# A change to a kernel

A Trainium2 kernel in Tile for eight cores. Each change is traced through the code before it is run; then its result is given, and at the end why.

## The reference

~~~python
import numpy as np
import jax
import jax.numpy as jnp
def _softmax(x, axis=-1):
    return jax.nn.softmax(x, axis=axis)
def _gelu(x):
    return jax.nn.gelu(x, approximate=True)
def _silu(x):
    return jax.nn.silu(x)
def _sigmoid(x):
    return jax.nn.sigmoid(x)
def _layernorm(x, axis=-1, eps=1e-05):
    m = jnp.mean(x, axis=axis, keepdims=True)
    v = jnp.var(x, axis=axis, keepdims=True)
    return (x - m) / jnp.sqrt(v + eps)
def _scatter_add(tgt, idx, src, axis=0):
    return tgt.at[idx].add(src)
def _segment_sum(src, seg, n):
    return jax.ops.segment_sum(src, seg, n)
kernel_name = 'mk_sandwich_d1_jaxref_r8_e9c993'
def setup_float32(seed: int=0):
    np.random.seed(seed)
    _w = jnp.asarray
    def _L0_attn_setup():
        import jax, jax.numpy as jnp
        import numpy as np
        B, T, C = (2, 256, 128)
        LAT = 32
        N_HEAD = 16
        HEAD_DIM = C // N_HEAD
        SCALE = 1.0 / np.sqrt(HEAD_DIM).astype(np.float32)
        key = jax.random.key(0)
        ks = jax.random.split(key, 9)
        s_in = 0.02
        return {'x': jax.random.normal(ks[0], (B, T, C), dtype=jnp.float32), 'wq_lat': jax.random.normal(ks[1], (C, LAT), dtype=jnp.float32) * s_in, 'wk_lat': jax.random.normal(ks[2], (C, LAT), dtype=jnp.float32) * s_in, 'wv_lat': jax.random.normal(ks[3], (C, LAT), dtype=jnp.float32) * s_in, 'wq_heads': jax.random.normal(ks[4], (LAT, C), dtype=jnp.float32) * s_in, 'wk_heads': jax.random.normal(ks[5], (LAT, C), dtype=jnp.float32) * s_in, 'wv_heads': jax.random.normal(ks[6], (LAT, C), dtype=jnp.float32) * s_in, 'w_proj': jax.random.normal(ks[7], (C, C), dtype=jnp.float32) * s_in, 'b_proj': jnp.zeros((C,), dtype=jnp.float32)}
    _L0_attn_in = _L0_attn_setup()
    def _L0_ffn_setup():
        import jax, jax.numpy as jnp
        import numpy as np
        D = 128
        E = 12
        HS = 2 * D
        HR = 3 * D
        TAU = 1.5
        def _geglu(h):
            a, g = jnp.split(h, 2, axis=-1)
            return a * jax.nn.gelu(g, approximate=False)
        key = jax.random.key(0)
        ks = jax.random.split(key, 12)
        def xavier(k, shape):
            fan_in, fan_out = (shape[-2], shape[-1])
            lim = jnp.sqrt(6.0 / (fan_in + fan_out))
            return jax.random.uniform(k, shape, jnp.float32, -lim, lim)
        x = jax.random.normal(ks[0], (2, 128, D), jnp.float32)
        Ws1 = xavier(ks[1], (D, 2 * HS))
        bs1 = jnp.zeros((2 * HS,), jnp.float32)
        Ws2 = xavier(ks[2], (HS, D))
        bs2 = jnp.zeros((D,), jnp.float32)
        We1 = xavier(ks[3], (E, D, 2 * HR))
        be1 = jnp.zeros((E, 2 * HR), jnp.float32)
        We2 = xavier(ks[4], (E, HR, D))
        be2 = jnp.zeros((E, D), jnp.float32)
        Wr = xavier(ks[5], (D, E))
        br = jnp.zeros((E,), jnp.float32)
        return {'x': x, 'Ws1': Ws1, 'bs1': bs1, 'Ws2': Ws2, 'bs2': bs2, 'We1': We1, 'be1': be1, 'We2': We2, 'be2': be2, 'Wr': Wr, 'br': br}
    _L0_ffn_in = _L0_ffn_setup()
    _d = {'L0_attn_x': _L0_attn_in['x'], 'L0_attn_wq_lat': _L0_attn_in['wq_lat'], 'L0_attn_wk_lat': _L0_attn_in['wk_lat'], 'L0_attn_wv_lat': _L0_attn_in['wv_lat'], 'L0_attn_wq_heads': _L0_attn_in['wq_heads'], 'L0_attn_wk_heads': _L0_attn_in['wk_heads'], 'L0_attn_wv_heads': _L0_attn_in['wv_heads'], 'L0_attn_w_proj': _L0_attn_in['w_proj'], 'L0_attn_b_proj': _L0_attn_in['b_proj'], 'L0_ffn_Ws1': _L0_ffn_in['Ws1'], 'L0_ffn_bs1': _L0_ffn_in['bs1'], 'L0_ffn_Ws2': _L0_ffn_in['Ws2'], 'L0_ffn_bs2': _L0_ffn_in['bs2'], 'L0_ffn_We1': _L0_ffn_in['We1'], 'L0_ffn_be1': _L0_ffn_in['be1'], 'L0_ffn_We2': _L0_ffn_in['We2'], 'L0_ffn_be2': _L0_ffn_in['be2'], 'L0_ffn_Wr': _L0_ffn_in['Wr'], 'L0_ffn_br': _L0_ffn_in['br']}
    _x0 = _d['L0_attn_x']
    _d['L0_attn_x'] = jax.random.normal(jax.random.fold_in(jax.random.key(0), 1), (16, 512, 128), dtype=_x0.dtype)
    del _x0
    return _d
def reference_float32(L0_attn_x, L0_attn_wq_lat, L0_attn_wk_lat, L0_attn_wv_lat, L0_attn_wq_heads, L0_attn_wk_heads, L0_attn_wv_heads, L0_attn_w_proj, L0_attn_b_proj, L0_ffn_Ws1, L0_ffn_bs1, L0_ffn_Ws2, L0_ffn_bs2, L0_ffn_We1, L0_ffn_be1, L0_ffn_We2, L0_ffn_be2, L0_ffn_Wr, L0_ffn_br):
    def _L0_attn_ref(x, wq_lat, wk_lat, wv_lat, wq_heads, wk_heads, wv_heads, w_proj, b_proj):
        import jax, jax.numpy as jnp
        import numpy as np
        B, T, C = (2, 256, 128)
        LAT = 32
        N_HEAD = 16
        HEAD_DIM = C // N_HEAD
        SCALE = 1.0 / np.sqrt(HEAD_DIM).astype(np.float32)
        Bx, Tx, Cx = x.shape
        q = x @ wq_lat @ wq_heads
        k = x @ wk_lat @ wk_heads
        v = x @ wv_lat @ wv_heads
        q = q.reshape(Bx, Tx, N_HEAD, HEAD_DIM).transpose(0, 2, 1, 3)
        k = k.reshape(Bx, Tx, N_HEAD, HEAD_DIM).transpose(0, 2, 1, 3)
        v = v.reshape(Bx, Tx, N_HEAD, HEAD_DIM).transpose(0, 2, 1, 3)
        att = jnp.einsum('bhqd,bhkd->bhqk', q, k) * SCALE
        causal = jnp.tril(jnp.ones((Tx, Tx), dtype=bool))
        att = jnp.where(causal[None, None], att, -jnp.inf)
        att = jax.nn.softmax(att, axis=-1)
        y = jnp.einsum('bhqk,bhkd->bhqd', att, v)
        y = y.transpose(0, 2, 1, 3).reshape(Bx, Tx, Cx)
        return y @ w_proj + b_proj
    def _L0_ffn_ref(x, Ws1, bs1, Ws2, bs2, We1, be1, We2, be2, Wr, br):
        import jax, jax.numpy as jnp
        import numpy as np
        D = 128
        E = 12
        HS = 2 * D
        HR = 3 * D
        TAU = 1.5
        def _geglu(h):
            a, g = jnp.split(h, 2, axis=-1)
            return a * jax.nn.gelu(g, approximate=False)
        B, T, Dm = x.shape
        xf = x.reshape(-1, Dm)
        ys = _geglu(xf @ Ws1 + bs1) @ Ws2 + bs2
        logits = (xf @ Wr + br) / TAU
        top_val, top_idx = jax.lax.top_k(logits, 2)
        top_w = jax.nn.softmax(top_val, axis=-1)
        onehot = jax.nn.one_hot(top_idx, E, dtype=x.dtype)
        w = jnp.einsum('nke,nk->ne', onehot, top_w)
        h = jnp.einsum('nd,edh->enh', xf, We1) + be1[:, None, :]
        act = _geglu(h)
        yE = jnp.einsum('enh,ehd->end', act, We2) + be2[:, None, :]
        yr = jnp.einsum('end,ne->nd', yE, w)
        return (ys + yr).reshape(B, T, Dm)
    x = L0_attn_x
    x = x + _layernorm(_L0_attn_ref(_layernorm(x, axis=-1), L0_attn_wq_lat, L0_attn_wk_lat, L0_attn_wv_lat, L0_attn_wq_heads, L0_attn_wk_heads, L0_attn_wv_heads, L0_attn_w_proj, L0_attn_b_proj), axis=-1)
    x = x + _layernorm(_L0_ffn_ref(_layernorm(x, axis=-1), L0_ffn_Ws1, L0_ffn_bs1, L0_ffn_Ws2, L0_ffn_bs2, L0_ffn_We1, L0_ffn_be1, L0_ffn_We2, L0_ffn_be2, L0_ffn_Wr, L0_ffn_br), axis=-1)
    return x
_drawn_inputs = setup_float32
def setup_float32(seed=0):
    import zlib
    import numpy as np
    out = dict(_drawn_inputs(seed))
    spreads = {'L0_attn_b_proj': (0.0, 0.1),
     'L0_ffn_bs1': (0.0, 0.1),
     'L0_ffn_bs2': (0.0, 0.1),
     'L0_ffn_be1': (0.0, 0.1),
     'L0_ffn_be2': (0.0, 0.1),
     'L0_ffn_br': (0.0, 0.1)}
    factors = {'L0_attn_wq_lat': 8.0,
     'L0_attn_wk_lat': 8.0,
     'L0_attn_wv_lat': 4.041,
     'L0_attn_wq_heads': 8.0,
     'L0_attn_wk_heads': 8.0,
     'L0_attn_wv_heads': 3.88,
     'L0_attn_w_proj': 3.796}
    for name, (base, spread) in spreads.items():
        noise = np.random.default_rng([zlib.crc32(name.encode()), seed]).standard_normal(out[name].shape)
        drawn = base * np.exp(spread * noise) if base else spread * noise
        out[name] = jnp.asarray(drawn.astype(out[name].dtype))
    for name, factor in factors.items():
        out[name] = (out[name] * factor).astype(out[name].dtype)
    return out
def setup_inputs():
    return {k: jnp.asarray(v).astype(jnp.bfloat16) for k, v in setup_float32(0).items()}
def reference(**inputs):
    out = reference_float32(**{k: v.astype(jnp.float32) for k, v in inputs.items()})
    return jax.tree.map(lambda v: v.astype(jnp.bfloat16), out)
~~~

## The kernel

This version passes the check below. Parts that the changes do not touch are left out, as marked.

~~~python
from concourse.libnrt import PhysicalAddress, get_dma_mask_from_physical, logical_to_physical_core_id
import math
import concourse.bass as bass
import concourse.tile as tile
from concourse import mybir
BF = mybir.dt.bfloat16
F16 = mybir.dt.float16
F32 = mybir.dt.float32
U32 = mybir.dt.uint32
I16 = mybir.dt.int16
ACTF = mybir.ActivationFunctionType
ALU = mybir.AluOpType
AX = mybir.AxisListType
LIM = 1e26
RD = 4
NS = 1024
WIN = [min(512, NS // (r + 1)) for r in range(12)]
CAP = [320, 216, 170, 160, 148, 128, 112, 96, 88, 80, 72, 64]
ES = 768 + 384
ET = mybir.EngineType
def input_shard_spec():
    return {"L0_attn_x": (("core_a", "core_b", "hbm"), None, None)}
def kernel(tc, ins, outs):
    nc = tc.nc
    out = outs[0]
    V, G, S, T = nc.vector, nc.gpsimd, nc.scalar, nc.tensor
    SC = 1.0 / (8.0 ** 0.5)
    EPS = 1e-5
    with tc.sbuf_pool(name="const", bufs=1) as cp, tc.sbuf_pool(name="work", bufs=2) as wp, \
            tc.sbuf_pool(name="pp", bufs=6) as ppool, \
            tc.psum_pool(name="ps_m", bufs=2) as ps_m:
        cm_s, cm_y = tc.psum_pool(name="ps_s", bufs=2), tc.psum_pool(name="ps_y", bufs=1)
        ps_s, ps_y = cm_s.__enter__(), cm_y.__enter__()
        S.preload_act_table_set("natural_log_exp_and_others")
        x = cp.tile([128, 8, 128], BF, name="x")
        lat = cp.tile([128, 96], BF, name="lat")
        hd, hdv = cp.tile([64, 128], BF, name="hd"), cp.tile([32, 128], BF, name="hdv")
        hds = [hd, hd, hdv]
        xin = lambda b: ins["L0_attn_x"][b, :, :].rearrange("(h p t) c -> p h (t c)", h=2, t=2)
        xh = lambda b: x[:, 4 * b:4 * b + 4, :].rearrange("p (h t) c -> p h (t c)", h=2)
        nc.sync.dma_start(out=xh(0)[:, 0], in_=xin(0)[:, 0])
        ld = lambda e, i, n: (e.dma_start(out=lat[:, 32 * i:32 * i + 32], in_=ins[f"L0_attn_w{n}_lat"][:, :]),
                              e.dma_start(out=hd[32 * i:32 * i + 32, :] if i < 2 else hdv[:], in_=ins[f"L0_attn_w{n}_heads"][:, :]))
        ld(nc.scalar, 0, "q")
        ld(nc.sync, 1, "k")
        nc.sync.dma_start(out=xh(0)[:, 1], in_=xin(0)[:, 1])
        ld(nc.sync, 2, "v")
        nc.sync.dma_start(out=xh(1), in_=xin(1))
        wraw2 = cp.tile([128, 128], BF, name="wraw2")
        nc.sync.dma_start(out=wraw2[:], in_=ins["L0_attn_w_proj"][:, :])
        braw = cp.tile([128, 128], BF, name="braw")
        nc.sync.dma_start(out=braw[:], in_=ins["L0_attn_b_proj"][:].rearrange("(o c) -> o c", o=1).broadcast_to([128, 128]))
        wall = cp.tile([128, 12, ES], BF, name="wall")
        wflat = wall[:].rearrange("p e h -> p (e h)")
        wbr = wp.tile([128, 8, 512], BF, name="Pw")[:].rearrange("p a b -> p (a b)")
        wraw, brow = wbr[:, 0:524], wbr[:, 524:1048]
        bra = wp.tile([128, 2, 4, NS], F16, name="Poh", bufs=1)[:].rearrange("p a b c -> p (a b c)").bitcast(BF)
        brs = [bra[:, 2304 * i:2304 * i + 2304] for i in range(3)] + [wp.tile([128, 8, 512], BF, name="Pw")[:].rearrange("p a b -> p (a b)")[:, 0:2304]]
        be = ins["L0_ffn_be1"][:, :].rearrange("(o e) h -> o e h", o=1)
        one = lambda a: a.rearrange("(o c) -> o c", o=1)
        nc.sync.dma_start(out=wraw[0:127, 0:512], in_=ins["L0_ffn_Ws1"][0:127, :])
        nc.sync.dma_start(out=wraw[0:127, 512:524], in_=ins["L0_ffn_Wr"][0:127, :])
        nc.sync.dma_start(out=wraw[127:128, 0:512], in_=one(ins["L0_ffn_bs1"][:]))
        nc.sync.dma_start(out=wraw[127:128, 512:524], in_=one(ins["L0_ffn_br"][:]))
        nc.sync.dma_start(out=wall[127:128, :, 0:768], in_=be)
        ws2 = cp.tile([128, 2, 128], BF, name="ws2")
        nc.sync.dma_start(out=ws2[:], in_=ins["L0_ffn_Ws2"][:, :].rearrange("(k p) d -> p k d", p=128))
        b2 = cp.tile([128, 128], BF, name="b2")
        gT = [cp.tile([128, 512], BF, name=f"gT{b}") for b in range(2)]
        for e in range(0, 12, 3):
            nc.sync.dma_start(out=wall[0:127, e:e + 3, 0:768],
                              in_=ins["L0_ffn_We1"][e:e + 3, 0:127, :].rearrange("e p h -> p e h"))
        identb = cp.tile([128, 128], BF, name="identb")
        ident = cp.tile([128, 128], F16, name="ident")
        ones = cp.tile([128, 128], BF, name="ones")
        tri = cp.tile([128, 128], BF, name="tri")
        mq = cp.tile([128, 8], F32, name="mq")
        epsc = cp.tile([128, 1], F32, name="epsc")
        sums = cp.tile([128, 44], F32, name="sums")
        nhalf = cp.tile([128, 8], F32, name="nhalf")
        onesj = cp.tile([128, 4, 32], BF, name="onesj")
        wpe = cp.tile([128, 128], BF, name="wpe")
        u32 = lambda ap: ap.bitcast(U32)
        vp, xg = [], []
        for b in range(2):
            vp.append(cp.tile([128, 4, 4, 160], BF, name=f"vp{b}"))
            xg.append(cp.tile([128, NS + 512], F16, name=f"xg{b}"))
        man = tc.manual_schedule(engines={ET.PE, ET.Activation, ET.DVE})
        man.__enter__()
        V.memset(onesj[:], 0.0)
        V.memset(wpe[:], 0.0)
        G.memset(ones[:], 1.0)
        G.affine_select(out=identb[:], in_=ones[:], pattern=[[1, 128]], compare_op=ALU.is_equal, fill=0.0, base=0, channel_multiplier=-1)
        V.memset(epsc[:], EPS)
        V.memset(nhalf[:], -0.5)
        for j in range(4):
            V.memset(onesj[:, j, 8 * j:8 * j + 8], 1.0)
        V.memset(vp[0][:], 0.0)
        V.tensor_copy(out=ident[:], in_=identb[:])
        V.tensor_reduce(out=mq[:], in_=identb[:].rearrange("p (i j d) -> p j i d", i=2, j=8), axis=AX.XY, op=ALU.add)
        def warm(n):
            pm = ps_m.tile([128, 2, 128], F32, name="pm", tag="m")
            for _ in range(n):
                T.matmul(pm[:], lhsT=wpe[:], rhs=wpe[:].unsqueeze(1).broadcast_to([128, 2, 128]), start=True, stop=True)
        iota12 = cp.tile([128, 12], F32, name="iota12")
        iota_s = cp.tile([128, NS], F16, name="iota_s")
        info0 = cp.tile([128, 4], F32, name="info0")
        islot = cp.tile([128, 8], F32, name="islot")
        eoff = cp.tile([128, 12], F32, name="eoff")
        every = cp.tile([128, 2, 8, 512], BF, name="every")
        def late_consts():
            for t_ in brs:
                G.memset(u32(t_[96:128]), 0)
            G.memset(u32(b2[:]), 0)
            nc.sync.dma_start(out=b2[0:12, :], in_=ins["L0_ffn_be2"][:, :])
            nc.sync.dma_start(out=b2[12:13, :], in_=one(ins["L0_ffn_bs2"][:]))
            G.memset(u32(brow[96:128]), 0)
            G.affine_select(out=tri[:], in_=ones[:], pattern=[[1, 128]], compare_op=ALU.is_gt, fill=0.0, base=0, channel_multiplier=-1)
            G.iota(iota12[:], pattern=[[1, 12]], base=0, channel_multiplier=0, allow_small_or_imprecise_dtypes=True)
            G.iota(iota_s[:], pattern=[[1, NS]], base=0, channel_multiplier=0, allow_small_or_imprecise_dtypes=True)
            G.iota(islot[:], pattern=[[128, 8]], base=0, channel_multiplier=1, allow_small_or_imprecise_dtypes=True)
            G.iota(info0[:], pattern=[[128, 4]], base=0, channel_multiplier=1, allow_small_or_imprecise_dtypes=True)
            G.iota(eoff[:], pattern=[[ES, 12]], base=0, channel_multiplier=0, allow_small_or_imprecise_dtypes=True)
            brow_load()
            G.memset(nslots[:], float(NS))
            G.memset(ebase[:], math.exp(1 / 1.5))
            G.memset(mone[:], -1.0)
            for r in range(12):
                G.memset(caps[:, r:r + 1], float(CAP[r]))
            for b in range(2):
                G.memset(u32(gT[b][:]), 0)
                G.memset(u32(xg[b][:, NS:]), 0)
            for i, t_ in enumerate(brs):
                nc.sync.dma_start(out=t_[0:127].rearrange("p (e h) -> p e h", e=3), in_=ins["L0_ffn_We1"][3 * i:3 * i + 3, 127:128, :].rearrange("e p h -> p e h").broadcast_to([127, 3, 768]))
            for k in range(3):
                nc.sync.dma_start(out=wall[:, :, 768 + 128 * k:896 + 128 * k], in_=ins["L0_ffn_We2"][:, 128 * k:128 * k + 128, :].rearrange("e p d -> p e d"))
        def brow_load():
            nc.sync.dma_start(out=brow[0:127, 0:512], in_=ins["L0_ffn_Ws1"][127:128, :].broadcast_to([127, 512]))
            nc.sync.dma_start(out=brow[0:127, 512:524], in_=ins["L0_ffn_Wr"][127:128, :].broadcast_to([127, 12]))
        ws1 = cp.tile([128, 524], F16, name="ws1")
        wall16 = wflat.bitcast(F16).rearrange("p (e h) -> p e h", e=12)
        def fold_weights():
            V.tensor_tensor(out=ws1[:], in0=wraw, in1=brow, op=ALU.subtract)
            yield
            for i in range(12):
                V.tensor_tensor(out=wall16[:, i, 0:768], in0=wall[:, i, 0:768], in1=brs[i // 3].rearrange("p (e h) -> p e h", e=3)[:, i % 3], op=ALU.subtract)
                yield
        def drain(g):
            for _ in g:
                pass
        def ln_stats(src, n, tag, act=False):
            st = wp.tile([128, n, 6], F32, name="st", tag="st" + tag)
            mv = wp.tile([128, n, 2], F32, name="mv", tag="mv" + tag)
            rs = wp.tile([128, n], F32, name="rs", tag="rs" + tag)
            for t in range(n):
                V.bn_stats(out=st[:, t, :], in_=src(t))
            for t in range(n):
                V.bn_aggr(out=mv[:, t, :], in_=st[:, t, :])
            if act:
                S.activation(out=rs[:], in_=mv[:, :, 1], func=ACTF.Ln, bias=epsc[:])
                S.activation(out=rs[:], in_=rs[:], func=ACTF.Exp, scale=-0.5)
            else:
                V.tensor_scalar(out=rs[:], in0=mv[:, :, 1], scalar1=EPS, scalar2=None, op0=ALU.add)
                G.tensor_tensor(out=rs[:], in0=rs[:], in1=nhalf[:, 0:n], op=ALU.pow)
            return mv, rs
        def normalized(src, mv, rs, xn, t0, n):
            for t in range(n):
                V.tensor_scalar(out=xn[:, t0 + t, :], in0=src(t), scalar1=mv[:, t, 0:1], scalar2=rs[:, t:t + 1], op0=ALU.subtract, op1=ALU.mult)
        mine = cp.tile([128, 8, 128], BF, name="mine")
        x1 = cp.tile([128, 8, 128], F32, name="x1")
        wqkv = cp.tile([128, 384], F16, name="wqkv")
        def qkv_weights(i0, i1):
            rows = slice(32 * i0, 32 * i1)
            n = 32 * (i1 - i0)
            pt = ps_m.tile([96, 128], BF, name="pm", tag="m")
            T.transpose(pt[0:n], lat[:, rows], identb[:])
            latT = wp.tile([64, 128], BF, name="latT")
            V.tensor_copy(out=latT[0:n], in_=pt[0:n])
            yield
            pw = ps_s.tile([128, 2, 512], F32, name="s_ps") if i0 == 0 else ps_m.tile([128, 1, 512], F32, name="pm", tag="m")
            for i in range(i1 - i0):
                T.matmul(pw[:, i, 0:128], lhsT=latT[32 * i:32 * i + 32, :], rhs=hds[i0 + i][32 * i:32 * i + 32, :], start=True, stop=True, tile_position=(32 * i, 0))
            (S.copy if i0 == 0 else V.tensor_copy)(out=wqkv[:, 128 * i0:128 * i1].rearrange("p (a c) -> p a c", c=128), in_=pw[:, 0:i1 - i0, 0:128])
        def qkv(b, h, st):
            src = lambda t: x[:, 4 * b + 2 * h + t, :]
            first = b + h == 0
            mv, rs = ln_stats(src, 2, "a", act=first)
            yield
            xn = wp.tile([128, 2, 128], F16, name="xna")
            normalized(src, mv, rs, xn, 0, 2)
            yield
            pT = ps_m.tile([128, 2, 128], F16, name="pm", tag="m")
            for t in range(2):
                T.transpose(pT[:, t, :], xn[:, t, :], ident[:])
            xT = wp.tile([128, 256], F16, name="xTa")
            V.tensor_copy(out=xT[:].rearrange("c (p t) -> c p t", t=2), in_=pT[:].rearrange("c t p -> c p t"))
            yield
            if h == 0:
                st["qm"] = wp.tile([128, 8, 512], F16, name="qm")
                st["kT"] = wp.tile([128, 512], F16, name="kT")
            qs = slice(256 * h, 256 * h + 256)
            qm, kT = st["qm"], st["kT"]
            pk = ps_m.tile([128, 512], F32, name="pm", tag="m")
            T.matmul(pk[:, 0:256], lhsT=wqkv[:, 128:256], rhs=xT[:], start=True, stop=True)
            pq = ps_m.tile([128, 512], F32, name="pm", tag="m") if first else pk
            q0 = 0 if first else 256
            T.matmul(pq[:, q0:q0 + 256], lhsT=wqkv[:, 0:128], rhs=xT[:], start=True, stop=True)
            qT = wp.tile([128, 512], F16, name="qT", tag="qT", bufs=3)
            V.tensor_copy(out=kT[:, qs], in_=pk[:, 0:256])
            (S.copy if first else V.tensor_copy)(out=qT[:, 0:256], in_=pq[:, q0:q0 + 256])
            for j in (0, 1, 4, 5, 2, 3, 6, 7):
                V.tensor_scalar(out=qm[:, j, qs], in0=qT[:, 0:256], scalar1=mq[:, j:j + 1], scalar2=None, op0=ALU.mult)
            yield
            pv = ps_m.tile([128, 2, 128], F32, name="pm", tag="m")
            for t in range(2):
                T.matmul(pv[:, t, :], lhsT=xT[:, 128 * t:128 * t + 128], rhs=wqkv[:, 256:384], start=True, stop=True)
            V.tensor_copy(out=vp[b][:, 2 * h:2 * h + 2, :, :].rearrange("p t i (j e) -> p (t i) j e", e=40)[:, :, :, 0:8],
                          in_=pv[:].rearrange("p t (i j d) -> p (t i) j d", i=4, j=4))
        GROUPS = [[(j, 0, 256 * (j % 2), 0, 256) for j in jj] for jj in ((0, 1), (2, 3))]
        GROUPS += [[(j, 1, 128 * j, 128, 128) for j in range(4)]]
        GROUPS += [[(j, kb, 256 * kb, 256, 256) for kb in (0, 1)] for j in range(4)]
        GROUPS += [[(j, 2, 256 * (j % 2), 256, 256) for j in jj] for jj in ((0, 1), (2, 3))]
        GROUPS += [[(j, 3, 128 * j, 384, 128) for j in range(4)]]
        NG, NA = len(GROUPS), 3
        def s_mm(b, st, u):
            segs, sp = GROUPS[u // 2], u % 2
            s_ps = ps_s.tile([128, 2, 512], F32, name="s_ps")
            for (j, kb, co, q0, n) in segs:
                for s in range(2):
                    hs = slice(64 * s, 64 * s + 64)
                    T.matmul(s_ps[:, s, co:co + n], lhsT=st["kT"][hs, 128 * kb:128 * kb + 128],
                             rhs=st["qm"][hs, 4 * sp + j, q0:q0 + n], start=True, stop="MT" not in st, tile_position=(64 * s, 0))
                    if "MT" in st:
                        c = 2 * (4 * sp + j) + s
                        T.matmul(s_ps[:, s, co:co + n], lhsT=identb[:, c:c + 1].broadcast_to([128, 128]), rhs=st["MT"][:, q0:q0 + n], start=False, stop=True)
            st["s", u] = s_ps
        def softexp(b, st, u):
            segs = GROUPS[u // 2]
            P = ppool.tile([128, 2, 512], BF, name="P")
# ... lines 240 to 251 left out
        def pv_mm(b, st, gi, den):
            h = int(gi >= NA)
            if gi in (0, NA) and not den:
                st["YD", h] = ps_y.tile([128, 2, 256], F32, name="YD", tag=f"YD{h}")
# ... lines 256 to 259 left out
            for si, (j, kb, co, q0, n) in enumerate(GROUPS[gi]):
                for i in range(4):
                    lh = onesj[:, j, :] if den else vp[b][:, kb, i, 32 * j:32 * j + 32]
                    T.matmul(dst[32 * i:32 * i + 32, den, q0 - 256 * h:q0 - 256 * h + n], lhsT=lh, rhs=Ps[i % 2][:, i // 2, co:co + n],
                             start=(first and si == 0), stop=(last and si == len(GROUPS[gi]) - 1), tile_position=(0, 32 * i), skip_group_check=True)
        def normalize(b, st, h):
            yd = st["YD", h]
            lnd = wp.tile([128, 256], F32, name="lnd", tag="gel", bufs=3)
            rec = wp.tile([128, 256], F32, name="rec", tag="qT", bufs=3)
            S.activation(out=lnd[:], in_=yd[:, 1, :], func=ACTF.Ln)
            S.activation(out=rec[:], in_=lnd[:], func=ACTF.Exp, scale=-1.0, accum_out=None if "MT" in st else sums[:, 40 + 2 * b + h:41 + 2 * b + h])
            yT = wp.tile([128, 256], F16, name="yT")
            V.tensor_tensor(out=yT[:], in0=yd[:, 0, :], in1=rec[:], op=ALU.mult)
            st["yT", h] = yT
        ebase, mone = cp.tile([128, 4], F32, name="ebase"), cp.tile([128, 4], F32, name="mone")
        okd = cp.tile([128, 44], BF, name="okd")
        okc = cp.tile([1, 68], F32, name="okc")
        caps = cp.tile([1, 12], F32, name="caps")
        nslots = cp.tile([1, 2, 13], F32, name="nslots")
        def check_counts(b, regs):
            n = nslots[:, b]
            G.tensor_copy(out=n[:, 0:12], in_=regs[0:1, 1, :])
            d = wp.tile([1, 12], F32, name="dcount")
            G.tensor_tensor(out=d[:], in0=n[:, 1:13], in1=n[:, 0:12], op=ALU.subtract)
            G.tensor_tensor(out=d[:], in0=d[:], in1=caps[:], op=ALU.subtract)
            G.tensor_scalar(out=okc[:, 44 + 12 * b:56 + 12 * b], in0=d[:], scalar1=0.0, scalar2=128.0, op0=ALU.is_le, op1=ALU.mult)
        def unsafe():
            V.tensor_scalar(out=okd[:], in0=sums[:], scalar1=LIM, scalar2=None, op0=ALU.is_le)
            pz = ps_m.tile([1, 44], F32, name="pm", tag="m")
            T.matmul(pz[:], lhsT=ones[:, 0:1], rhs=okd[:], start=True, stop=True)
            V.tensor_copy(out=okc[:, 0:44], in_=pz[:])
            z = wp.tile([1, 2], F32, name="z")
            V.tensor_reduce(out=z[:, 0:1], in_=okc[:], axis=AX.X, op=ALU.min)
            fl = wp.tile([1, 2], I16, name="fl")
            V.tensor_scalar(out=fl[:, 0:1], in0=z[:, 0:1], scalar1=127.5, scalar2=None, op0=ALU.is_lt)
            return fl
        def everywhere(fl):
            _, v_ = nc.values_load_multi_w_load_instructions(fl[0:1, 0:1], engines=[ET.PE, ET.Activation, ET.DVE, ET.Pool, ET.SP], min_val=0, max_val=1,
                                                             skip_runtime_bounds_check_because="a comparison")
            return v_[0]
        def row_max(b, st):
            st["MT"] = wp.tile([128, 512], BF, name="MT", tag="qT", bufs=3)
            for qb in range(4):
                M = wp.tile([128, 128], BF, name="M", tag="Rv", bufs=1)
                V.memset(M[:], 0.0)
                for u in range(8):
                    s_ps = ps_s.tile([128, 2, 512], F32, name="s_ps")
# ... lines 307 to 309 left out
                    sc = wp.tile([128, 8, 512], BF, name="Pw")[:, 0:4, :].rearrange("p a b -> p (a b)").bitcast(F32).rearrange("p (s k) -> p s k", s=2)
# ... lines 311 to 313 left out
                pt = ps_m.tile([128, 128], BF, name="pm", tag="m")
                T.transpose(pt[:], M[:], identb[:])
                V.tensor_scalar(out=st["MT"][:, 128 * qb:128 * qb + 128], in0=pt[:], scalar1=-1.0, scalar2=None, op0=ALU.mult)
        wproj, bproj = cp.tile([128, 128], F16, name="wproj"), cp.tile([128, 128], F16, name="bproj")
        def center_proj():
            for raw, dst in ((wraw2, wproj), (braw, bproj)):
                m = wp.tile([128, 1], F32, name="cmean", bufs=2)
                V.tensor_reduce(out=m[:], in_=raw[:], axis=AX.X, op=ALU.add)
                V.tensor_scalar(out=m[:], in0=m[:], scalar1=1.0 / 128, scalar2=None, op0=ALU.mult)
                V.tensor_scalar(out=dst[:], in0=raw[:], scalar1=m[:], scalar2=None, op0=ALU.subtract)
        def post(b, st, h):
            yT = st["yT", h]
            pa = ps_m.tile([128, 2, 128], F32, name="pm", tag="m")
# ... lines 327 to 329 left out
            if h == 0:
                st["xn2"] = wp.tile([128, 4, 128], F16, name="xn2")
                st["xT2"] = wp.tile([128, 512], F16, name="xT2")
                st["mx"] = wp.tile([128, 4, 8], F32, name="mx")
                st["ix"] = wp.tile([128, 4, 8], U32, name="ix")
                st["sel2"] = wp.tile([128, 2, 4, 12], F32, name="sel2")
                st["sel"] = wp.tile([128, 4, 12], BF, name="sel")
# ... lines 337 to 348 left out
            pT = ps_m.tile([128, 2, 128], F16, name="pm", tag="m")
# ... lines 350 to 353 left out
            pl = ps_m.tile([128, 2, 12], F32, name="pm", tag="m")
# ... lines 355 to 357 left out
            lg = wp.tile([128, 2, 12], F32, name="lg")
# ... lines 359 to 364 left out
            ixf = wp.tile([128, 2, 2], F32, name="ixf")
# ... lines 366 to 369 left out
        def route(b, st):
            mx, sel2, sel = st["mx"], st["sel2"], st["sel"]
            pc = ps_m.tile([128, 5, 12], F32, name="pm", tag="m")
# ... lines 373 to 375 left out
            cnt = wp.tile([128, 5, 12], F32, name="cnt")
            V.tensor_copy(out=cnt[:], in_=pc[:])
            key = wp.tile([128, 12], F32, name="key")
            V.scalar_tensor_tensor(out=key[:], in0=cnt[:, 4, :], scalar=16.0, in1=iota12[:], op0=ALU.mult, op1=ALU.subtract)
            q12 = [128, 12, 12]
            cm = wp.tile([128, 2, 12, 12], F32, name="cm")
# ... lines 382 to 384 left out
            ro = wp.tile([128, 2, 12], F32, name="ro")
            V.tensor_reduce(out=ro[:], in_=cm[:], axis=AX.X, op=ALU.add)
            posE = wp.tile([128, 4, 12], F32, name="posE")
            V.tensor_tensor(out=posE[:], in0=cnt[:, 0:4, :], in1=ro[:, 1, :].unsqueeze(1).broadcast_to([128, 4, 12]), op=ALU.add)
            pp_ = wp.tile([128, 2, 4, 12], F32, name="pp_")
            V.tensor_tensor(out=pp_[:], in0=sel2[:], in1=posE[:].unsqueeze(1).broadcast_to([128, 2, 4, 12]), op=ALU.mult)
            pos = wp.tile([128, 2, 4], F32, name="pos")
            V.tensor_reduce(out=pos[:], in_=pp_[:], axis=AX.X, op=ALU.add)
            md = wp.tile([128, 3, 4], F32, name="md")
# ... lines 394 to 398 left out
            R = wp.tile([128, 12, 12], F32, name="R")
            V.tensor_tensor(out=R[:], in0=iota12[:].unsqueeze(2).broadcast_to(q12), in1=ro[:, 0, :].unsqueeze(1).broadcast_to(q12), op=ALU.is_equal)
            Rv = wp.tile([128, 2, 12, 12], F32, name="Rv", bufs=1)
            for k in range(2):
                V.tensor_tensor(out=Rv[:, k], in0=R[:], in1=(ro[:, 1, :] if k else eoff[:]).unsqueeze(1).broadcast_to(q12), op=ALU.mult)
            regs = wp.tile([128, 2, 12], F32, name="regs")
            V.tensor_reduce(out=regs[:], in_=Rv[:], axis=AX.X, op=ALU.add)
            ri = wp.tile([128, 2, 16], I16, name="ri")
# ... lines 407 to 410 left out
        def gates(st):
            mx, sel2 = st["mx"], st["sel2"]
            w2 = wp.tile([128, 2, 4], F32, name="w2")
            e_ = wp.tile([128, 4], F32, name="dlt")
# ... lines 415 to 419 left out
            gt2 = wp.tile([128, 2, 4, 12], F32, name="gt2")
            G.tensor_tensor(out=gt2[:], in0=sel2[:], in1=w2[:].unsqueeze(3).broadcast_to([128, 2, 4, 12]), op=ALU.mult)
            gate = wp.tile([128, 4, 13], BF, name="gate")
            G.memset(gate[:, :, 12:13], 1.0)
            G.tensor_tensor(out=gate[:, :, 0:12], in0=gt2[:, 0], in1=gt2[:, 1], op=ALU.add)
            st["w2"], st["gate"] = w2, gate
        def onehots(st, h, on_act=()):
            if h == 0:
                st["PD"] = wp.tile([128, 2, 4, NS], F16, name="Poh", bufs=1)
            hs = slice(512 * h, 512 * h + 512)
            md = st["md"]
            for t0 in (0, 2):
                for t in (t0, t0 + 1):
                    if t in on_act:
                        S.activation(out=st["PD"][:, 1, t, hs], in_=iota_s[:, hs], func=ACTF.Abs, scale=2.0, bias=md[:, 0, t:t + 1])
                for t in (t0 + 1, t0):
                    P, Q = st["PD"][:, 0, t, hs], st["PD"][:, 1, t, hs]
                    if t in on_act:
                        V.tensor_scalar(out=P, in0=Q, scalar1=md[:, 2, t:t + 1], scalar2=None, op0=ALU.is_equal)
                        st["Ps", t] = (0,)
                    else:
                        for k in range(2):
                            V.tensor_scalar(out=st["PD"][:, k, t, hs], in0=iota_s[:, hs], scalar1=st["pos"][:, k, t:t + 1], scalar2=None, op0=ALU.is_equal)
                        st["Ps", t] = (0, 1)
                yield
        def dispatch(b, st):
            xn2 = st["xn2"]
            for h in range(2):
                px = ps_m.tile([128, 512], F32, name="pm", tag="m")
                for t in range(4):
                    for k in st["Ps", t]:
                        T.matmul(px[:], lhsT=xn2[:, t, :], rhs=st["PD"][:, k, t, 512 * h:512 * h + 512], start=(t + k == 0), stop=(t == 3 and k == st["Ps", t][-1]))
                    if t == 1:
                        yield
                S.copy(out=xg[b][:, 512 * h:512 * h + 512], in_=px[:])
                yield
        def slot_info(st):
            info = wp.tile([128, 4, 4], F16, name="info")
            w2 = st["w2"]
            G.tensor_copy(out=info[:, :, 0], in_=info0[:])
            G.tensor_copy(out=info[:, :, 1], in_=w2[:, 1, :])
            G.tensor_tensor(out=info[:, :, 2], in0=w2[:, 0, :], in1=w2[:, 1, :], op=ALU.subtract)
            G.tensor_copy(out=info[:, :, 3], in_=st["pos"][:, 0, :])
            yield
            pi = ps_m.tile([128, 8, 4], F32, name="pm", tag="m")
            for blk in range(8):
                for t in range(4):
                    for k in st["Ps", t]:
                        T.matmul(pi[:, blk, :], lhsT=st["PD"][:, k, t, 128 * blk:128 * blk + 128], rhs=info[:, t, :], start=(t + k == 0), stop=(t == 3 and k == st["Ps", t][-1]))
                if blk == 3:
                    yield
            yield
            si = wp.tile([128, 8, 4], F32, name="sinfo")
            V.tensor_copy(out=si[:], in_=pi[:])
            V.tensor_tensor(out=si[:, :, 3], in0=si[:, :, 3], in1=islot[:], op=ALU.is_equal)
            V.tensor_tensor(out=si[:, :, 2], in0=si[:, :, 2], in1=si[:, :, 3], op=ALU.mult)
            V.tensor_tensor(out=si[:, :, 1], in0=si[:, :, 1], in1=si[:, :, 2], op=ALU.add)
            st["si"] = si
        def scatter(st, npool):
            st["Pw"] = wp.tile([128, 8, 512], BF, name="Pw")
            for blk in range(8):
                for e_, c in ([(V, slice(0, 512))] if blk >= npool else [(G, slice(0, 256)), (G, slice(256, 512))]):
                    e_.tensor_scalar(out=st["Pw"][:, blk, c], in0=iota_s[:, c], scalar1=st["si"][:, blk, 0:1], scalar2=st["si"][:, blk, 1:2], op0=ALU.is_equal, op1=ALU.mult)
                if blk % 2:
                    yield
        def fetch(b, ri):
            ws = {}
            _, wd = nc.values_load_multi_w_load_instructions(ri[0:1, 0, RD:12], engines=[ET.SP], min_val=0, max_val=11 * ES, skip_runtime_bounds_check_because="argsort of 12 expert counts")
            for r in range(RD, 12):
                ws[r] = wp.tile([128, ES], BF, name=f"wsort{r}", bufs=1)
                nc.sync.dma_start(out=ws[r][:], in_=wflat[:, bass.ds(wd[r - RD], ES)])
            return ws
        def registers(st, rd):
            ri = st["ri"]
            why = "argsort of 12 expert counts; starts are sums of counts"
            _, st["wo"] = nc.values_load_multi_w_load_instructions(ri[0:1, 0, 0:rd], engines=[ET.PE], min_val=0, max_val=11 * ES, skip_runtime_bounds_check_because=why)
            _, st["so"] = nc.values_load_multi_w_load_instructions(ri[0:1, 1, 0:12], engines=[ET.PE], min_val=0, max_val=NS, skip_runtime_bounds_check_because=why)
            _, st["sv"] = nc.values_load_multi_w_load_instructions(ri[0:1, 1, 0:12], engines=[ET.Activation], min_val=0, max_val=NS, skip_runtime_bounds_check_because=why)
        def stream(b, st, ranks, cap, via_act):
            w16 = wflat.bitcast(F16)
            todo, downs, depth = [], [], 2 if via_act else 1
            def product():
                dst, c0, n, W, ha, gel, r, last = todo.pop(0)
                V.tensor_tensor(out=dst[:, c0:c0 + n, 0:W], in0=ha[:, 0:n * W].rearrange("p (c w) -> p c w", c=n),
                                in1=gel[:, 0:n * W].rearrange("p (c w) -> p c w", c=n), op=ALU.mult)
                return [(r, dst)] if last and r >= 0 else []
            def down(r, act):
                W = cap[r]
                w2_ = (lambda c: wflat[:, bass.ds(st["wo"][r] + 768 + 128 * c, 128)]) if r < len(st["wo"]) else (lambda c: st["ws"][r][:, 768 + 128 * c:896 + 128 * c])
                py = ps_f.tile([128, 512], F32, name="y", tag="y", bufs=2)
                for c in range(3):
                    T.matmul(py[:, 0:W], lhsT=w2_(c), rhs=act[:, c, 0:W], start=(c == 0), stop=(c == 2))
                S.copy(out=st["yg"][:, bass.ds(st["sv"][r], W)], in_=py[:, 0:W])
                st["down"] = r
            for r in ranks:
                if r < 0:
                    W, nch, rhs = 512, 2, st["xT2"][:]
                    w1 = lambda c: ws1[:, 128 * c:128 * c + 128]
                    st["acts"] = dst = wp.tile([128, 2, 512], BF, name="acts")
                else:
                    if r == 0:
                        st["yg"] = wp.tile([128, NS + 512], BF, name="yg")
                    W, nch, rhs = cap[r], 3, xg[b][:, bass.ds(st["so"][r], cap[r])]
                    if r < len(st["wo"]):
                        w1 = lambda c: w16[:, bass.ds(st["wo"][r] + 128 * c, 128)]
                    else:
                        w1 = lambda c: st["ws"][r][:].bitcast(F16)[:, 128 * c:128 * c + 128]
                    dst = wp.tile([128, 3, 512], BF, name="act", bufs=3)
                per = max(1, min(nch, 512 // W))
                for c0 in range(0, nch, per):
                    n = min(per, nch - c0)
                    hg = ps_f.tile([128, 512], F32, name="h", tag="h", bufs=2 if "MT" in st else 4)
                    if 2 * n * W > 512:
                        ha = ps_f.tile([128, 512], F32, name="h", tag="h", bufs=2 if "MT" in st else 4)
                    else:
                        ha = hg[:, n * W:2 * n * W]
                    for o, h_ in ((nch, hg), (0, ha)):
                        for c in range(n):
                            T.matmul(h_[:, W * c:W * c + W], lhsT=w1(o + c0 + c), rhs=rhs, start=True, stop=True)
                    gel = wp.tile([128, 512], BF, name="gel", bufs=3)
                    S.activation(out=gel[:, 0:n * W], in_=hg[:, 0:n * W], func=ACTF.Gelu)
                    if st.get("warm"):
                        warm(st["warm"])
                    if via_act:
                        hb = wp.tile([128, 512], BF, name="hb", tag="qT", bufs=3)
                        S.copy(out=hb[:, 0:n * W], in_=ha[:, 0:n * W])
                        ha = hb
                    for d in downs:
                        down(*d)
                    downs = product() if len(todo) == depth else []
                    todo.append((dst, c0, n, W, ha, gel, r, c0 + n == nch))
                    yield
            while downs or todo:
                for d in downs:
                    down(*d)
                downs = product() if todo else []
                yield
        def combine(b, st, cut):
            gate, Pw = st["gate"], st["Pw"]
            pg = ps_m.tile([13, 512], BF, name="pm", tag="m")
            for t in range(4):
                T.transpose(pg[:, 128 * t:128 * t + 128], gate[:, t, :], identb[:])
            V.tensor_copy(out=gT[b][0:13, :], in_=pg[:])
            yield
            po = st["po"] = ps_m.tile([128, 4, 128], F32, name="pm", tag="m")
            for t in range(4):
                ts = slice(128 * t, 128 * t + 128)
                T.matmul(po[:, t, :], lhsT=gT[b][:, ts], rhs=b2[:], start=(t == 0), stop=False, skip_group_check=True)
                for c in range(2):
                    T.matmul(po[:, t, :], lhsT=st["acts"][:, c, ts], rhs=ws2[:, c, :], start=False, stop=False, skip_group_check=True)
            yield
            ys = wp.tile([128, 8, 128], BF, name="ys")
            def turned(b0, b1):
                pt_ = ps_m.tile([128, 8, 128], BF, name="pm", tag="m")
                for blk in range(b0, b1):
                    T.transpose(pt_[:, blk, :], st["yg"][:, 128 * blk:128 * blk + 128], identb[:])
                S.copy(out=ys[:, b0:b1, :], in_=pt_[:, b0:b1, :])
            def summed(ts, b0, b1):
                for t in ts:
                    for blk in range(b0, b1):
                        T.matmul(po[:, t, :], lhsT=Pw[:, blk, 128 * t:128 * t + 128], rhs=ys[:, blk, :], start=False, stop=(t == 3 and blk == 7), skip_group_check=True)
            turned(0, cut)
            yield
            if cut < 8:
                summed((0, 1), 0, cut)
                yield
                turned(cut, 8)
                summed((2, 3), 0, cut)
                summed(range(4), cut, 8)
            else:
                for t in range(4):
                    summed((t,), 0, 8)
                    if t < 3:
                        yield
            yield
        def finish_(b, st):
            po = st["po"]
            mv, rs = ln_stats(lambda t: po[:, t, :], 4, "d")
            yield
            nm = wp.tile([128, 4], F32, name="nm")
            V.scalar_tensor_tensor(out=nm[:], in0=mv[:, :, 0], scalar=-1.0, in1=rs[:], op0=ALU.mult, op1=ALU.mult)
            res = wp.tile([128, 4, 128], F32, name="fin", bufs=1)
            x1b = x1[:, 4 * b:4 * b + 4, :]
            for t in range(4):
                if t < 2:
                    V.tensor_scalar(out=res[:, t, :], in0=po[:, t, :], scalar1=rs[:, t:t + 1], scalar2=nm[:, t:t + 1], op0=ALU.mult, op1=ALU.add)
                else:
                    S.activation(out=res[:, t, :], in_=po[:, t, :], func=ACTF.Identity, scale=rs[:, t:t + 1], bias=nm[:, t:t + 1])
            for t in (0, 2):
                G.tensor_tensor(out=mine[:, 4 * b + t:4 * b + t + 2, :], in0=res[:, t:t + 2, :], in1=x1b[:, t:t + 2, :], op=ALU.add)
        def finish_last(b, po):
            res = wp.tile([128, 4, 128], F32, name="fin", bufs=1)
            x1b = x1[:, 4 * b:4 * b + 4, :]
            mvs = []
            for t0, tag in ((0, "b"), (2, "c")):
                st = wp.tile([128, 2, 6], F32, name="st", tag="st" + tag)
                mv = wp.tile([128, 2, 2], F32, name="mv", tag="mv" + tag)
                for t in range(2):
                    V.bn_stats(out=st[:, t, :], in_=po[:, t0 + t, :])
                for t in range(2):
                    V.bn_aggr(out=mv[:, t, :], in_=st[:, t, :])
                mvs.append(mv)
            for t0, tag, mv in ((0, "b", mvs[0]), (2, "c", mvs[1])):
                rs = wp.tile([128, 2], F32, name="rs", tag="rs" + tag)
                S.activation(out=rs[:], in_=mv[:, :, 1], func=ACTF.Ln, bias=epsc[:])
                S.activation(out=rs[:], in_=rs[:], func=ACTF.Exp, scale=-0.5)
                nm = wp.tile([128, 4], F32, name="nm")[:, 0:2]
# ... lines 627 to 642 left out
        def pv(i):
            if 0 <= i < 4 * NG:
                b, k = divmod(i, 2 * NG)
                pv_mm(b, (st0, st1)[b], k // 2, k % 2)
        def attn(b, st, s0, nxt=None):
            def ahead(u):
                if u < 2 * NG:
                    s_mm(b, st, u)
                elif nxt is not None:
                    s_mm(1 - b, nxt, u - 2 * NG)
# ... lines 653 to 661 left out
        def onehots0():
            for h in range(2):
                yield from onehots(st0, h)
        gens["h"] = onehots0()
        w = lambda: warm(1)
        nz = lambda b, h: lambda: (normalize(b, (st0, st1)[b], h), warm(1))
        zv = lambda i: lambda: G.memset(u32(vp[1][:, i].rearrange("p b c -> p (b c)")), 0)
        hooks = {0: ["wv", "B0", late_consts, lambda: warm(4)], 1: ["wv", "B0", lambda: warm(2)], 2: ["A0", "B0", w], 3: [w, zv(0)], 4: ["A1", w, zv(1)], 5: [center_proj, w, zv(2)], 6: ["B0", "A1"], 7: [w, zv(3)],
                 8: ["A1"], 9: ["A1", nz(0, 0)], 10: ["f", w], 11: ["pA0", "A1"], 12: ["B1", w], 13: ["pA0", "f", w], 14: ["B1", w], 15: ["pA0", "f", w], 16: ["B1"], 17: ["pA0", "f"], 18: ["B1"], 19: ["pA0", "f"],
# ... lines 671 to 686 left out
        with tc.psum_pool(name="ps_f", bufs=1, reuse_waits="tile") as ps_f:
            drain(gens["f"])
            gens["e0"] = stream(0, st0, [-1] + list(range(12)), CAP, True)
            gens["e1"] = stream(1, st1, [-1] + list(range(12)), CAP, False)
            gens["i0"], gens["i1"] = slot_info(st0), slot_info(st1)
            gens["s0"], gens["s1"] = scatter(st0, 6), scatter(st1, 2)
# ... lines 693 to 781 left out
~~~

## The check

Each version is built for the chip and then run in the instruction-level simulator with its race detector on. The run must end, and the outputs must be finite and agree with the reference within bounds. A version can fail by a data race, a semaphore race, a deadlock, NaN or inf, wrong values, a read of memory that it has not written, or a refusal by the build. The simulator fills memory that was never written with NaN and refuses most reads of bytes that still belong to an earlier tile. Tile gives a tile its slot at its first write; tiles of one tag take their slots in the order in which the code first writes them, while other ready work may be reordered; a deadlock over slots is found when the kernel is built. The race detector takes semaphore waits and drains, with what follows from them, as order. Queue order serves between TensorE's matmuls and transposes, except in the row-tile case below; on another engine it does not order a compute instruction's write after an earlier compute instruction's read, whatever the distance. It also counts as data races, when nothing orders them, two engines on one PSUM bank and 32-partition quadrant, reads included; two matmuls from different row tiles of one tiling mode into one bank and quadrant; and two Pool instructions in which different Q7 cores both read or both write the same 16 partitions, the cores being counted from each operand's start partition. A wait on an engine's compute instruction covers its earlier compute instructions. Most reads of SBUF or PSUM bytes last written under another tensor's name are refused, padding included.

## Change 1, to the kernel above

~~~diff
--- before.py
+++ after.py
@@ -15,7 +15,7 @@
 RD = 4
 NS = 1024
 WIN = [min(512, NS // (r + 1)) for r in range(12)]
-CAP = [320, 216, 170, 160, 148, 128, 112, 96, 88, 80, 72, 64]
+CAP = [192, 192, 170, 160, 148, 128, 112, 96, 88, 80, 72, 64]
 ES = 768 + 384
 ET = mybir.EngineType
 def input_shard_spec():
~~~

### Trace

1. The diff has one hunk. `CAP` goes from `[320, 216, 170, ...]` to `[192, 192, 170, ...]`; ranks 2 to 11 keep their values. It feeds `caps` (memset values 0 and 1), `cap[r]` in `stream` (PSUM tags "h" and "y", tiles `gel`, `hb`, `act`), the read window of `xg`, and the write window of `yg`. No tile shape, tag or bufs count changes. `WIN` is untouched.

2. Chunking, rank 0, before: W=320, `per = max(1, min(nch, 512 // W))` = 1. That gives three trips with n=1, and 2·320=640>512, so `ha` takes its own "h" tile: six "h" tiles. After: W=192, per=min(3,2)=2. Trip c0=0 has n=2 and 2·2·192=768>512, hence a separate `ha`. Trip c0=2 has n=1 and 384≤512, so `ha = hg[:, 192:384]`. That is three "h" tiles and two yields.

3. Rank 1, before: W=216, per=2, 864>512 separate, then 432 shared. After: 768 separate, then 384 shared, the same trip structure. Rank 2 (middle, W=170): per=3, 1020>512, unchanged. Rank 11 (W=64): per=3, 384≤512, unchanged.

4. Does any output leave a bank? With n=2 the matmuls write columns 0:192 and 192:384 of a 512-column fp32 tile, within 2 KiB. The shared tile reaches column 384. `down` writes `py[:, 0:192]`. The groups in one bank each use start and stop on one matmul and are not left open, so a later bit clear does not destroy a sum; the PSUM page of the Trainium skill says the clear touches bits, not data.

5. Does the product cover `act`? Trip 0 writes `dst[:, 0:2, 0:192]` from `ha[:, 0:384]` viewed as c=2, and trip 1 writes `dst[:, 2:3, 0:192]`. `down` reads `act[:, c, 0:192]` for c=0..2. Everything read has been written. `last` is c0+n==3, true only on trip 1, so `down` follows the final product.

6. Are slots kept? Tag "h" has 4 buffers. A trip writes at most two, with `todo` holding depth 2 when `via_act`, where `hb` replaces the PSUM operand. For the second batch depth 1 keeps at most one earlier pair, so 2+2=4 at most. Rank -1 already demands that: W=512, n=1, separate tiles. `gel` bufs=3 also sees no deeper queue.

7. Register windows: `xg[b][:, bass.ds(so, 192)]` with start at most 1024 ends at 1216, inside 1536. `yg` writes likewise end at 1216.

8. Does `yg` remain covered? Rank r writes `cap[r]` columns from its start, 192 for ranks 0 and 1, and the next rank starts at start+count. For count≤192 the tail is overwritten by later ranks in ACT order. For count>192 on rank 0 or 1, columns start+192 up to the next start stay unwritten in the fast stream, and `turned` transposes `yg` columns 0:1024. NaN would then reach `pt_`, which `S.copy` reads.

9. What guards that? `check_counts` forms d = count − caps and `is_le` 0 times 128; an excess gives 0, `unsafe` takes the minimum, and `fl` becomes 1 below 127.5. `everywhere` puts it on five engines. The caps stored and the widths used are the same list, so the guard tightens with the change. The branch itself is in lines 693 to 781, left out, as is the order of fast path and fallback.

10. Do the counts exceed 192? Each batch has 512 tokens and 1024 slots over 12 experts, 85.3 on average. Router biases have spread 0.1 against logits of spread near 1.35 before the division, so skew must come from shared attention components. 192 is 2.25 times the mean for rank 0. Rank 1 is bounded by 512 and a count above 192 there would require two such experts. The page cannot settle rank 0; this is the one open risk.

11. Interleaving: rank 0 yields two times instead of three, so `gens["e0"]` and `gens["e1"]` finish one step earlier. Earlier `down` only brings `yg` sooner for `turned`. The steps that pull the generators are left out.

12. Weighing: shapes, banks, slots and windows all close. The riskiest access is the `turned` read of `yg` when a count passes 192, which would bring NaN on the way; the guard in `check_counts` with `caps` set by `float(CAP[r])` closes it as far as the printed lines show. The forecast is a pass, with NaN as the likeliest failure.

Verdict before the run: it passes the check (chance of passing: 60 in 100).

### Result

The version produced NaN or inf.

~~~text
concourse.bass_interp.WorkerFailure: Worker process crashed during simulation: 1 (exit code 1), 8 (exit code 1)
Worker 1 raised bass_rust.NonfiniteError: pm_2190 has 4352 nan elements, 3.3203125%
(The other workers' errors are in this exception's `raised`, and on stderr.)
~~~

## Trying a fix

Step 8's gap is real, and step 10's open risk set it off. `pm_2190` matches `pt_`, 131072 elements; 4352 NaN are 34 `yg` columns, consistent with a worker 1 rank-0 count of 226. Worker 8 gives no count. Unless `yg` is cleared before `down`, rank 0's window must cover its count; 256 still allows two chunks.

~~~diff
--- before.py
+++ after.py
@@ -16,5 +16,5 @@
 NS = 1024
 WIN = [min(512, NS // (r + 1)) for r in range(12)]
-CAP = [192, 192, 170, 160, 148, 128, 112, 96, 88, 80, 72, 64]
+CAP = [256, 192, 170, 160, 148, 128, 112, 96, 88, 80, 72, 64]
 ES = 768 + 384
 ET = mybir.EngineType
~~~

With 256, `per` is 2 and the trips stay those of the change: one separate pair, then one shared tile filled exactly to column 512. The `xg` and `yg` windows end by 1280, inside 1536. A count of 226 is covered. The risk is a count above 256 in another batch, or a rank-1 count above 192 that the first NaN hid; neither can be read from the page, so a pass is only likelier than not. Chance of passing: 64 in 100.

The patched version passed the check.

The run confirms that a rank-0 window of 256 and a rank-1 window of 192 leave no gap in `yg` on these inputs; it was not run on a chip. The patch cures the fault by computing the lost columns. It gives up 64 of the 128 columns cut from rank 0. Other inputs could still exceed a cap; clearing `yg` before `down` would keep those gaps finite.

## Why change 1 failed

The deciding rule is the check's: memory never written holds NaN, so unless `yg` is cleared before `down`, each rank's window must reach the next rank's start, which lies at start plus count. Before the change, 320 and 216 left no such gap on these inputs.

On a chip the unwritten columns would hold stale bytes in a result the guard is meant to reject. Whether that result is really discarded rests on the fallback in the left-out lines; if it is, only the checker objects.

The trace in hindsight. Step 8 found the gap in `yg` and that `turned` reads it. Step 9 describes the flag correctly and says that the order of fast path and fallback is not printed. Step 12 went wrong in letting `check_counts` close the read. The guard only computes a flag: it does not stop `down` from leaving gaps or `turned` from reading them, and `gens["e0"] = stream(0, st0, [-1] + list(range(12)), CAP, True)` is created under no printed condition.

Step 10 left the counts open, saying that the page cannot settle rank 0, and step 12 then leaned to a pass. The setup and reference print everything that fixes the counts, though they are laborious by hand. The old cap of 320 against a mean of 85.3 hinted that 192 could be exceeded somewhere among eight cores and two batches. The pass of the patched version places the overflow in rank 0: rank 1 kept 192 and left no gap.

The chunk counts, PSUM widths and window ends in steps 2 to 7 recount correctly.

To carry over. When a change shrinks a capacity on a speculative path with an overflow flag, check which bytes an overflow leaves unwritten and who reads them before the flag can discard the result; a correct fallback does not keep NaN out of the first pass.
